# A change to a kernel

A Trainium2 kernel in raw Bass. Each change is traced through the code before it is run; then its result is given, and at the end why.

## The inputs

From the reference program:

~~~python
kernel_name = 'mk_perceiver_d4_seqx_r8_4cad73'
~~~

The reference program's inputs, by name, type and shape:

~~~text
x: float32 [4, 128, 128]
ctx_1024: float32 [4, 2048, 128]
mask_SxS2_bk1: bool [128, 2048]
L0_xattn_Wq: float32 [128, 128]
L0_xattn_bq: float32 [128]
L0_xattn_Wk: float32 [128, 128]
L0_xattn_bk: float32 [128]
L0_xattn_Wv: float32 [128, 128]
L0_xattn_bv: float32 [128]
L0_xattn_Wo: float32 [128, 128]
L0_xattn_bo: float32 [128]
L0_attn_ln_g: float32 [128]
L0_attn_ln_b: float32 [128]
L0_attn_w1_w: float32 [128, 128]
L0_attn_w1_b: float32 [128]
L0_attn_v1_w: float32 [128, 128]
L0_attn_v1_b: float32 [128]
L0_attn_w2_w: float32 [128, 128]
L0_attn_w2_b: float32 [128]
L0_attn_conv_w: float32 [128, 1, 3]
L0_attn_A_log: float32 [128, 16]
L0_attn_D_skip: float32 [128]
L0_attn_W_dt: float32 [128, 128]
L0_attn_b_dt: float32 [128]
L0_attn_W_B: float32 [128, 16]
L0_attn_W_C: float32 [128, 16]
L0_ffn_Wg: float32 [128, 8]
L0_ffn_W1: float32 [8, 128, 512]
L0_ffn_b1: float32 [8, 512]
L0_ffn_W2: float32 [8, 512, 128]
L0_ffn_b2: float32 [8, 128]
L1_xattn_Wq: float32 [128, 128]
L1_xattn_Wk: float32 [128, 128]
L1_xattn_Wv: float32 [128, 128]
L1_xattn_wq_h: float32 [128, 8]
L1_xattn_bq_h: float32 [8]
L1_xattn_wk_h: float32 [128, 8]
L1_xattn_bk_h: float32 [8]
L1_xattn_wv_h: float32 [128, 8]
L1_xattn_bv_h: float32 [8]
L1_xattn_Wo: float32 [128, 128]
L1_attn_Wqkv: float32 [128, 384]
L1_attn_bqkv: float32 [384]
L1_attn_Wproj: float32 [128, 128]
L1_attn_bproj: float32 [128]
L1_ffn_W_base: float32 [128, 128]
L1_ffn_b_base: float32 [128]
L1_ffn_W_enc: float32 [8, 128, 32]
L1_ffn_b_enc: float32 [8, 32]
L1_ffn_W_dec: float32 [8, 32, 128]
L1_ffn_b_dec: float32 [8, 128]
L1_ffn_W_down: float32 [8, 128, 64]
L1_ffn_b_down: float32 [8, 64]
L1_ffn_W_up: float32 [8, 64, 128]
L1_ffn_b_up: float32 [8, 128]
L1_ffn_connected_idx: int32 [8]
L2_xattn_Wq: float32 [128, 128]
L2_xattn_bq: float32 [128]
L2_xattn_Wk: float32 [128, 128]
L2_xattn_bk: float32 [128]
L2_xattn_Wv: float32 [128, 128]
L2_xattn_bv: float32 [128]
L2_attn_W_in: float32 [128, 128]
L2_attn_b_in: float32 [128]
L2_attn_B_mat: float32 [128, 16]
L2_attn_C_mat: float32 [16, 128]
L2_attn_W_B: float32 [128, 128]
L2_attn_b_B: float32 [128]
L2_attn_W_D: float32 [128, 128]
L2_attn_b_D: float32 [128]
L2_attn_W_out: float32 [128, 128]
L2_attn_b_out: float32 [128]
L2_attn_W_ig: float32 [128, 16]
L2_attn_b_ig: float32 [16]
L2_attn_W_fg: float32 [128, 16]
L2_attn_b_fg: float32 [16]
L2_attn_gamma: float32 [128]
L2_attn_beta: float32 [128]
L2_ffn_gate_w: float32 [16, 128]
L2_ffn_w1: float32 [16, 128, 512]
L2_ffn_w2: float32 [16, 512, 128]
L3_xattn_g_norm: float32 [128]
L3_xattn_null_kv: float32 [2, 64]
L3_xattn_Wq: float32 [128, 1024]
L3_xattn_Wkv: float32 [128, 2048]
L3_xattn_q_scale: float32 [64]
L3_xattn_k_scale: float32 [64]
L3_xattn_Wout: float32 [1024, 128]
L3_xattn_g_out: float32 [128]
L3_attn_Wq: float32 [128, 128]
L3_attn_Wk: float32 [128, 128]
L3_attn_Wv: float32 [128, 128]
L3_attn_Wfc: float32 [128, 128]
L3_attn_bfc: float32 [128]
L3_attn_gamma: float32 [128]
L3_attn_beta: float32 [128]
L3_ffn_input_ids: int32 [2, 64]
L3_ffn_gate_w: float32 [16, 128]
L3_ffn_gate_b: float32 [16]
L3_ffn_w13: float32 [16, 128, 128]
L3_ffn_w2: float32 [16, 128, 64]
L3_ffn_w13_s: float32 [128, 128]
L3_ffn_w2_s: float32 [128, 64]
~~~

## The kernel

This version passes the check below. Parts that the changes do not touch are left out, as marked.

~~~python
from contextlib import ExitStack
import concourse.bass as bass
import concourse.mybir as mybir
import numpy as np
F32 = mybir.dt.float32
I32 = mybir.dt.int32
U8 = mybir.dt.uint8
ALU = mybir.AluOpType
ACT = mybir.ActivationFunctionType
AX = mybir.AxisListType
P = 128
B = 4
T = B * P
S = 2048
NK = B * S
H = 16
HD = P // H
DH = 64
# ... lines 19 to 21 left out
KEY_TILES = S // P
# ... lines 23 to 29 left out
    def sends(self, signal):
        self.made[signal] = self.made.get(signal, 0) + 1
        return 1
    def sent(self, signal):
        return self.made[signal]
# ... lines 35 to 60 left out
def build(nc, d, cols, rows):
    with ExitStack() as ctx:
# ... lines 63 to 65 left out
        def sem(name):
            if name not in made:
                made[name] = ctx.enter_context(nc.semaphore(name))
            return made[name]
# ... lines 70 to 75 left out
        CK = sb("CK", [P, B * KEY_TILES, P])
        ARENA = sb("ARENA", [P, 18432])
# ... lines 78 to 90 left out
        WK = sb("WK", [P, H * DH])
# ... lines 92 to 96 left out
        PSUM = ctx.enter_context(nc.psum_tensor("PSUM", [P, 8, 512], F32))
# ... lines 98 to 100 left out
        def w(name, rows_=P):
            part, at, n = cols[name]
            return {"a": WA, "b": WB, "c": WC}[part][0:rows_, at:at + n]
# ... lines 104 to 106 left out
        def bank(k, rows_=P):
            return PSUM[0:rows_, k, :]
# ... lines 109 to 117 left out
        AC = Engine(nc.scalar)
        DV = Engine(nc.vector)
        PO = Engine(nc.gpsimd)
        mm, tp = nc.tensor.matmul, nc.tensor.transpose
        act, ve = nc.scalar.activation, nc.vector
# ... lines 123 to 134 left out
        PTL = ARENA[:, 12288:14336].rearrange("p (t n) -> p t n", t=KEY_TILES)
# ... lines 136 to 189 left out
        PR = ARENA[:, 12288:16384].rearrange("p (k n) -> p k n", k=2)
# ... lines 191 to 194 left out
        L9INV, OT8 = W8[:, 0:1024], W8[:, 1024:2048]
        PN = SPENT[:, 0:2048]
        KEEP_T = [KEYS[:, 0, :], KEYS[:, 1, :], W8[:, 512:1024], W8[:, 1024:1536]]
        KSQ = [W8[:, 1536:2048], HT[:, :], QT[:, :], OT[:, :], HN[:, :, :].rearrange("p b f -> p (b f)"),
               ACC[:, :, :].rearrange("p b f -> p (b f)")]
        NRM = TMP
        SCR, NKH, QSS = (SPENT[:, k:k + 64] for k in (4096, 4160, 4224))
        NSS, TOP, LOW, SHIFT, SCRC, NKC = (SPENT[:, k:k + 1] for k in range(4416, 4422))
        OAT = ACC
        GROUPS = NK // 512
        TILES = NK // P
        N8, SLOTS = 16, 16 * CAPACITY
        HALF = SLOTS // 2
        PAIRS8 = N8 // 2
        PW = 2 * FC * CAPACITY
        E8 = [ARENA[:, 14336 + e * NW:14336 + (e + 1) * NW] if e < 4 else
              ARENA[:, 4096 + (e - 4) * NW:4096 + (e - 3) * NW] if e < 14 else
              W8[:, (e - 14) * NW:(e - 13) * NW] for e in range(N8)]
        PLACED = SPARE[:, 0:B * SLOTS]
        PLACED_T = ARENA[0:CAPACITY, 0:4 * T].rearrange("p (k n) -> p k n", k=4)
        HID8 = SPARE[:, 2560:2560 + PAIRS8 * PW]
        XD = ARENA[:, 2048:2048 + SLOTS]
        OS = ARENA[0:CAPACITY, 2688:2688 + 4 * P].rearrange("p (k n) -> p k n", k=2)
        KT3 = KS[:, 0:512]
        V3 = ARENA[:, 0:512].rearrange("p (b f) -> p b f", b=B)
        HP = ARENA[:, 0:1024].rearrange("p (k n) -> p k n", k=2)
        TG = ARENA[:, 1024:2048].rearrange("p (k n) -> p k n", k=2)
        PAIRS = 9
        E11 = ARENA[:, 2048:2048 + PAIRS * 3 * P].rearrange("p (k n) -> p k n", k=PAIRS)
        PICK2 = ARENA[0:16, 2048 + PAIRS * 3 * P:2048 + PAIRS * 3 * P + 16 * DH]
        def key_plan(n0):
            plan, n, added = [], n0, n0 // 4
            for g in range(16):
                first, second = (3, 2) if g < 8 else (2, 2) if g < 14 else (0, 0)
                halves = list(range(added, n // 4))
                halves = halves[:2 - added % 2]
                turns = [h // 2 for h in (plan[-1][2] if plan else []) if h % 2]
                plan.append((list(range(n, n + first)), list(range(n + first, n + first + second)), halves, turns))
                added, n = added + len(halves), n + first + second
            assert added == n // 4 and not plan[-1][2]
            return plan
        work_v, work_o = {}, {}
        turns = [0]
# ... lines 238 to 253 stand in the diff
            def load(dst, src, signal):
                sync.dma_start(dst, src).then_inc(sem(signal), 16)
            load(X[:, :, :], d["x"], "dma_x")
            load(WA[:, :], d["wa"], "dma_wa")
            for c in range(B):
                load(CT[:, c * S:(c + 1) * S], d["ctxT"][:, c * S:(c + 1) * S], "dma_ctx%d" % c)
            load(WK[:, :], d["wk"], "dma_wk")
            nc.sync.wait_ge(sem("dma_ctx3"), SP.due("dma_ctx3"))
            load(ROWS[:, :], d["rows"].broadcast_to([P, d["rows"].shape[1]]), "dma_rows")
            load(WB[:, :], d["wb"], "dma_wb")
            load(MASK8[:, :], d["mask"], "dma_mask")
            load(IDX[:, :], d["idx"].broadcast_to([P, 8]), "dma_idx")
            load(CK[:, :, :].rearrange("p a b -> p (a b)"), d["l0f_experts"], "dma_experts")
            def keep_keys(n0):
                for n in range(n0, n0 + 64):
                    nc.sync.wait_ge(sem("keys_kept"), n + 1)
                    sync.dma_start(d["keys"][n // 8, :, (n % 8) * 512:(n % 8 + 1) * 512], KEEP_T[n % 4])\
                        .then_inc(sem("dma_keys%d" % (n % 4)), 16)
            keep_keys(0)
            nc.sync.wait_ge(sem("x_ready"), SP.due("x_ready", n=3))
            load(CK[:, :, :], d["ctxk"], "dma_ck")
            keep_keys(64)
            nc.sync.wait_ge(sem("x_ready"), SP.due("x_ready", n=2))
            load(W8[:, :], d["l2f_experts"][:, 14 * NW:16 * NW], "dma_moe8_early")
            load(ARENA[:, 14336:14336 + 4 * NW], d["l2f_experts"][:, 0:4 * NW], "dma_moe8_early")
            nc.sync.wait_ge(sem("x_ready"), SP.due("x_ready", n=2))
            load(ARENA[:, 4096:4096 + 4 * NW], d["l2f_experts"][:, 4 * NW:8 * NW], "dma_moe8")
            load(ARENA[:, 4096 + 4 * NW:4096 + 10 * NW], d["l2f_experts"][:, 8 * NW:14 * NW], "dma_moe8_late")
            load(WC, d["wc"], "dma_wc")
            nc.sync.wait_ge(sem("x_ready"), SP.due("x_ready", n=2))
            for k in range(4):
                nc.sync.wait_ge(sem("dma_keys%d" % k), 16 * 32)
            for g in range(GROUPS):
                if g >= 2:
                    nc.sync.wait_ge(sem("l3x_scores"), 8 * (g - 1))
                sync.dma_start(KG[:, g % 2, :, :].rearrange("p c n -> p (c n)"), d["keys"][g]).then_inc(sem("dma_keys_back%d" % (g % 2)), 16)
            nc.sync.wait_ge(sem("x_ready"), SP.due("x_ready"))
            load(ARENA[:, 2048:2048 + d["l3f_experts"].shape[1]], d["l3f_experts"], "dma_experts")
            sync.wait_ge(sem("x_ready"), 12)
            sync.dma_start(d["out"], X[:, :, :]).then_inc(sem("out_written"), 16)
            sync.wait_ge(sem("out_written"), 16)
        @block.gpsimd
        def _(gpsimd):
            def norm_pool():
                nc.gpsimd.wait_ge(sem("variance"), PO.due("variance"))
                nc.gpsimd.tensor_tensor(RSTD[:, :], VE[:, :], MHALF[:, :], ALU.pow).then_inc(sem("rstd"), PO.sends("rstd"))
            nc.gpsimd.memset(MHALF[:, :], -0.5).then_inc(sem("halves"), PO.sends("halves"))
            nc.gpsimd.wait_ge(sem("halves"), 1)
            norm_pool()
            def key_squares(n0):
                for n in range(n0, n0 + 64):
                    nc.gpsimd.wait_ge(sem("keys_kept"), n + 1)
                    if n >= 6:
                        nc.gpsimd.wait_ge(sem("key_squares_added"), (n - 6) // 4 + 1)
                    nc.gpsimd.tensor_tensor(KSQ[n % 6], KEEP_T[n % 4], KEEP_T[n % 4], ALU.mult)\
                        .then_inc(sem("key_squares"), PO.sends("key_squares"))
            key_squares(0)
            nc.gpsimd.wait_ge(sem("x_ready"), PO.due("x_ready"))
            nc.gpsimd.memset(CB[:, :, 0:P + 2:P + 1], 0.0).then_inc(sem("l0a_pads"), PO.sends("l0a_pads"))
            norm_pool()
            norm_pool()
            for half in range(2):
                nc.gpsimd.wait_ge(sem("l0a_decay"), PO.due("l0a_decay"))
                cut = DA.rearrange("p (n t) -> p n t", t=P)[:, :, 0:1]
                nc.gpsimd.memset(cut, 0.0).then_inc(sem("l0a_decay_cut"), PO.sends("l0a_decay_cut"))
            norm_pool()
            norm_pool()
            norm_pool()
            key_squares(64)
            norm_pool()
            norm_pool()
            norm_pool()
            norm_pool()
            norm_pool()
            nc.gpsimd.wait_ge(sem("l3x_null_square"), PO.due("l3x_null_square"))
# ... lines 329 to 335 stand in the diff
                nc.gpsimd.wait_ge(sem("l3x_probs"), PO.due("l3x_probs", n=2))
                nc.gpsimd.tensor_tensor(LS[b % 2], LS[b % 2], PR[:, t % 2, :], ALU.add)\
                    .then_inc(sem("l3x_summed"), PO.sends("l3x_summed"))
                nc.gpsimd.wait_ge(sem("l3x_summed"), PO.sent("l3x_summed"))
            norm_pool()
            norm_pool()
            norm_pool()
            norm_pool()
        @block.scalar
        def _(scalar):
            def turn_act(dst, scale=1.0, bias=0.0):
                nc.scalar.wait_ge(sem("turned"), AC.due("turned"))
                act(dst[:, :], bank(0), ACT.Identity, scale=scale, bias=bias).then_inc(sem("turned_kept"), AC.sends("turned_kept"))
            def keep_keys(units):
                for n in units:
                    nc.scalar.wait_ge(sem("key_rows"), n + 1)
                    if n >= 4:
                        nc.scalar.wait_ge(sem("key_squares"), n - 3)
                        nc.scalar.wait_ge(sem("dma_keys%d" % (n % 4)), 16 * (n // 4))
                    act(KEEP_T[n % 4], bank(5 + 2 * (n % 2)), ACT.Copy).then_inc(sem("keys_kept"), AC.sends("keys_kept"))
            def keep_norms(halves):
                for h in halves:
                    if h % 2:
                        nc.scalar.wait_ge(sem("key_squares_added"), h + 1)
                        if h // 2:
                            nc.scalar.wait_ge(sem("key_norms_turned"), h // 2)
                        act(NRM[:, :], bank(0), ACT.Copy).then_inc(sem("key_norms_kept"), AC.sends("key_norms_kept"))
            def keep_norm_rows(groups):
                for g in groups:
                    nc.scalar.wait_ge(sem("key_norms_turned"), g + 1)
                    src = PSUM[:, 0, :].rearrange("p (t j r) -> p (t j) r", t=4, j=4)[:, :, 0:4]
                    act(RK[:, g, :].rearrange("p (a r) -> p a r", r=4), src, ACT.Copy)\
                        .then_inc(sem("key_norm_rows"), AC.sends("key_norm_rows"))
            def core_act(groups, scale, plan=None):
                for g in range(groups):
                    first, second, halves, turned = plan[g] if plan else ([], [], [], [])
                    nc.scalar.wait_ge(sem("scores_shifted"), AC.due("scores_shifted"))
                    act(SX[:, g % 2, :], SX[:, g % 2, :], ACT.Exp, scale=scale).then_inc(sem("probs"), AC.sends("probs"))
                    keep_norm_rows(turned)
                    keep_keys(first)
# ... lines 376 to 379 left out
                    act(PT[:, g % 2, :], bank(3 + g % 2), ACT.Copy).then_inc(sem("pt_ready"), AC.sends("pt_ready"))
                    keep_norms(halves)
                    keep_keys(second)
            def long_act(scale, masked):
# ... lines 384 to 389 left out
                for b in range(B):
                    for c in range(4):
                        nc.scalar.wait_ge(sem("long_turned"), AC.due("long_turned"))
                        act(PTL[:, 4 * c:4 * c + 4, :], bank4(4 + c % 2), ACT.Copy).then_inc(sem("long_pt"), AC.sends("long_pt"))
# ... lines 394 to 396 left out
                    act(ZT[:, b * P:(b + 1) * P], PSUM[:, 6, 0:P], ACT.Copy).then_inc(sem("long_z_kept"), AC.sends("long_z_kept"))
# ... lines 398 to 426 left out
            for half in range(2):
                if half:
                    nc.scalar.wait_ge(sem("l0a_scan"), AC.due("l0a_scan"))
                for n in range(8):
                    last = act(DA[:, n * 512:(n + 1) * 512], DT, ACT.Exp, scale=ANEG[:, half * 8 + n:half * 8 + n + 1])
# ... lines 432 to 437 left out
            for e in range(N2):
                if e == 2:
                    nc.scalar.wait_ge(sem("gates_turned"), AC.due("gates_turned"))
                    act(GT[0:8, :], bank(6, 8), ACT.Copy).then_inc(sem("gates_kept"), AC.sends("gates_kept"))
# ... lines 442 to 452 left out
            act(TMP[:, :], bank(5), ACT.Copy).then_inc(sem("q_rows_kept"), AC.sends("q_rows_kept"))
            long_act(1.0, True)
            turn_act(OT)
            def pieces_act(dst):
                for j in range(0, H, 2):
                    nc.scalar.wait_ge(sem("pieces_even"), AC.due("pieces_even"))
                    act(dst[0:HD, :].rearrange("p (t j) -> p t j", j=H)[:, :, j], bank(3 + j % 4, HD), ACT.Copy)\
# ... lines 460 to 500 left out
            for s in range(2):
                nc.scalar.wait_ge(sem("l2f_part"), AC.due("l2f_part"))
                act(XD[:, s * HALF:(s + 1) * HALF], PSUM[:, 1 + s, 0:HALF], ACT.Copy)\
# ... lines 504 to 510 left out
            for g in range(PAIRS8):
# ... lines 512 to 514 left out
                    nc.scalar.wait_ge(sem("l2f_combined"), due)
                act(OS[:, g % 2, :], PSUM[0:CAPACITY, 5 + g % 2, 0:2 * P], ACT.Copy)\
                    .then_inc(sem("l2f_part_kept"), AC.sends("l2f_part_kept"))
                if g + 2 < PAIRS8:
                    hidden(g + 2)
            turn_act(HT, scale=w("l3x_gn"))
            for b in range(B):
                nc.scalar.wait_ge(sem("l3x_q"), AC.due("l3x_q"))
                due = AC.due("l3x_squares_summed", lag=2)
                if due is not None:
                    nc.scalar.wait_ge(sem("l3x_squares_summed"), due)
                src = PSUM[:, 2 * b:2 * b + 2, :].rearrange("p c n -> p (c n)")
                act(Q2[:, b % 2, :], src, ACT.Square).then_inc(sem("l3x_squares"), AC.sends("l3x_squares"))
            nc.scalar.wait_ge(sem("l3x_squares_ready"), AC.due("l3x_squares_ready"))
            act(QSS, QSS, ACT.Sqrt).then_inc(sem("l3x_norms"), AC.sends("l3x_norms"))
            nc.scalar.wait_ge(sem("l3x_scales"), AC.due("l3x_scales"))
            for b in range(B):
                nc.scalar.wait_ge(sem("l3x_q_turned"), AC.due("l3x_q_turned"))
                act(QSC[:, :, b * P:(b + 1) * P], PSUM[:, 2 * b:2 * b + 2, :].rearrange("p k (c n) -> p (k c) n", n=P),
                    ACT.Identity, scale=SCRC).then_inc(sem("l3x_q_scaled"), AC.sends("l3x_q_scaled"))
            nc.scalar.wait_ge(sem("l3x_null_scores"), AC.due("l3x_null_scores"))
            act(PN, PSUM[:, 2:6, :].rearrange("p c n -> p (c n)"), ACT.Exp, bias=SHIFT).then_inc(sem("l3x_null"), AC.sends("l3x_null"))
            def probs(t, half):
                nc.scalar.wait_ge(sem("l3x_scores_taken"), AC.due("l3x_scores_taken", n=2))
                p = PR[:, t % 2, half * 1024:(half + 1) * 1024]
                act(p, p, ACT.Exp, bias=SHIFT).then_inc(sem("l3x_probs"), AC.sends("l3x_probs"))
            def value_rows(t):
                nc.scalar.wait_ge(sem("l3x_value_rows"), 2 * t + 2)
                if t >= 2:
                    nc.scalar.wait_ge(sem("l3x_values"), t - 1)
                act(VT[:, t % 2, 512:1024], bank(work_v[2 * t + 1]), ACT.Copy)\
                    .then_inc(sem("l3x_last_values_kept"), AC.sends("l3x_last_values_kept"))
            value_rows(0)
            probs(0, 0)
            probs(0, 1)
            for t in range(TILES):
                if t and t % KEY_TILES == 0:
                    nc.scalar.wait_ge(sem("l3x_values"), t)
                    nc.scalar.wait_ge(sem("l3x_out_kept"), t // KEY_TILES - 1)
                    act(OT8, PSUM[:, 6:8, :].rearrange("p c n -> p (c n)"), ACT.Copy).then_inc(sem("l3x_o_kept"), AC.sends("l3x_o_kept"))
                if t + 1 < TILES:
# ... lines 556 to 564 stand in the diff
            turn_act(HT)
            nc.scalar.wait_ge(sem("l3a_qk"), AC.due("l3a_qk"))
            act(QT[:, :], bank(5), ACT.Copy).then_inc(sem("l3a_qk_kept"), AC.sends("l3a_qk_kept"))
            nc.scalar.wait_ge(sem("l3a_qk"), AC.due("l3a_qk"))
            act(KT3, bank(6), ACT.Copy).then_inc(sem("l3a_qk_kept"), AC.sends("l3a_qk_kept"))
            core_act(1, P ** -0.5)
            turn_act(OT, scale=w("l3a_gamma"), bias=w("l3a_beta"))
            turn_act(HT)
            nc.scalar.wait_ge(sem("logits"), AC.due("logits", n=3))
            act(LG, PSUM[:, 5, 0:64], ACT.Tanh, scale=0.5).then_inc(sem("l3f_scores"), AC.sends("l3f_scores"))
            def tanh(p):
                k = p % 2
                nc.scalar.wait_ge(sem("l3f_up"), AC.due("l3f_up"))
                due = AC.due("l3f_h", lag=2)
                if due is not None:
                    nc.scalar.wait_ge(sem("l3f_h"), due)
                act(TG[:, k, :], bank(1 + 2 * k), ACT.Tanh, scale=0.5).then_inc(sem("l3f_tanh"), AC.sends("l3f_tanh"))
            tanh(0)
            tanh(1)
            nc.scalar.wait_ge(sem("gates_turned"), AC.due("gates_turned"))
            act(GT[0:16, :], bank(6, 16), ACT.Copy).then_inc(sem("gates_kept"), AC.sends("gates_kept"))
            for p in range(2, PAIRS):
                tanh(p)
        @block.vector
        def _(vector):
            def norm_dve(src, turned=True):
                for b in range(B):
                    last = ve.bn_stats(ST[:, b, :], src[:, b, :])
                last.then_inc(sem("dve_step"), DV.sends("dve_step"))
                nc.vector.wait_ge(sem("dve_step"), DV.sent("dve_step"))
                for b in range(B):
                    last = ve.bn_aggr(MV[:, b, :], ST[:, b, :])
                last.then_inc(sem("dve_step"), DV.sends("dve_step"))
                nc.vector.wait_ge(sem("dve_step"), DV.sent("dve_step"))
                ve.tensor_scalar(VE[:, :], MV[:, :, 1], EPS, None, ALU.add).then_inc(sem("variance"), DV.sends("variance"))
                nc.vector.wait_ge(sem("rstd"), DV.due("rstd"))
                for b in range(B):
                    last = ve.tensor_scalar(HN[:, b, :], src[:, b, :], MV[:, b, 0:1], RSTD[:, b:b + 1],
                                            ALU.subtract, ALU.mult)
                signal = "tokens_ready" if turned else "dve_step"
                last.then_inc(sem(signal), DV.sends(signal))
# ... lines 606 to 609 left out
                last.then_inc(sem("dve_step"), DV.sends("dve_step"))
                nc.vector.wait_ge(sem("dve_step"), DV.sent("dve_step"))
                for b in range(B):
                    last = ve.bn_aggr(MV[:, b, :], ST[:, b, :])
                last.then_inc(sem("dve_step"), DV.sends("dve_step"))
                nc.vector.wait_ge(sem("dve_step"), DV.sent("dve_step"))
                ve.tensor_scalar(VE[:, :], MV[:, :, 1], EPS, None, ALU.add).then_inc(sem("variance"), DV.sends("variance"))
                nc.vector.wait_ge(sem("rstd"), DV.due("rstd"))
                ve.tensor_copy(RFIRST[:, :], RSTD[:, :]).then_inc(sem("dve_step"), DV.sends("dve_step"))
                nc.vector.wait_ge(sem("dve_step"), DV.sent("dve_step"))
                ve.tensor_tensor(VE[:, :], MV[:, :, 1], RFIRST[:, :], ALU.mult).then_inc(sem("dve_step"), DV.sends("dve_step"))
                nc.vector.wait_ge(sem("dve_step"), DV.sent("dve_step"))
                ve.tensor_tensor(VE[:, :], VE[:, :], RFIRST[:, :], ALU.mult).then_inc(sem("dve_step"), DV.sends("dve_step"))
                nc.vector.wait_ge(sem("dve_step"), DV.sent("dve_step"))
                ve.tensor_scalar(VE[:, :], VE[:, :], EPS, None, ALU.add).then_inc(sem("variance"), DV.sends("variance"))
                nc.vector.wait_ge(sem("rstd"), DV.due("rstd"))
                ve.tensor_tensor(RFIRST[:, :], RFIRST[:, :], RSTD[:, :], ALU.mult).then_inc(sem("dve_step"), DV.sends("dve_step"))
                nc.vector.wait_ge(sem("dve_step"), DV.sent("dve_step"))
# ... lines 628 to 633 left out
                ve.tensor_tensor(X[:, :, :], X[:, :, :], over(bias_row, B), ALU.add).then_inc(sem("dve_step"), DV.sends("dve_step"))
                nc.vector.wait_ge(sem("dve_step"), DV.sent("dve_step"))
# ... lines 636 to 639 left out
            def core_dve(groups, causal=None):
# ... lines 641 to 650 left out
                        ve.tensor_tensor(sx, s, over(causal, 4), ALU.add).then_inc(sem("dve_step"), DV.sends("dve_step"))
                        nc.vector.wait_ge(sem("dve_step"), DV.sent("dve_step"))
                        ve.tensor_reduce(MX[:, g % 2, :], sx, AX.X, ALU.max).then_inc(sem("dve_step"), DV.sends("dve_step"))
                        nc.vector.wait_ge(sem("dve_step"), DV.sent("dve_step"))
# ... lines 655 to 657 left out
                        ve.tensor_reduce(MX[:, g % 2, :], s, AX.X, ALU.max).then_inc(sem("dve_step"), DV.sends("dve_step"))
                        nc.vector.wait_ge(sem("dve_step"), DV.sent("dve_step"))
# ... lines 660 to 672 left out
                ve.reciprocal(L_INV[:, 0:4 * groups], L_SUM[:, 0:4 * groups]).then_inc(sem("dve_step"), DV.sends("dve_step"))
                nc.vector.wait_ge(sem("dve_step"), DV.sent("dve_step"))
# ... lines 675 to 704 left out
                .then_inc(sem("dve_step"), DV.sends("dve_step"))
            nc.vector.wait_ge(sem("dve_step"), DV.sent("dve_step"))
            ve.scalar_tensor_tensor(out=conv, in0=CB[:, :, 1:P + 1], scalar=w("l0a_conv")[:, 1:2], in1=conv,
                                    op0=ALU.mult, op1=ALU.add).then_inc(sem("dve_step"), DV.sends("dve_step"))
            nc.vector.wait_ge(sem("dve_step"), DV.sent("dve_step"))
# ... lines 710 to 720 left out
                .then_inc(sem("dve_step"), DV.sends("dve_step"))
            nc.vector.wait_ge(sem("dve_step"), DV.sent("dve_step"))
# ... lines 723 to 726 left out
                .then_inc(sem("dve_step"), DV.sends("dve_step"))
            nc.vector.wait_ge(sem("dve_step"), DV.sent("dve_step"))
# ... lines 729 to 735 left out
            ve.tensor_tensor(DTU, DT, U, ALU.mult).then_inc(sem("dve_step"), DV.sends("dve_step"))
            nc.vector.wait_ge(sem("dve_step"), DV.sent("dve_step"))
            for half in range(2):
                for n in range(8):
                    nc.vector.wait_ge(sem("l0a_bc"), DV.due("l0a_bc"))
                    if half:
                        nc.vector.wait_ge(sem("l0a_added"), DV.due("l0a_added"))
                    ve.tensor_tensor(DBU[:, n * 512:(n + 1) * 512], bank(SPREAD_BANKS[(n + half * 16) % 6]), DTU, ALU.mult)\
# ... lines 744 to 748 left out
                for n in range(8):
                    nc.vector.wait_ge(sem("l0a_bc"), DV.due("l0a_bc"))
                    ve.tensor_tensor(DBU[:, n * 512:(n + 1) * 512], HS[:, n * 512:(n + 1) * 512],
                                     bank(SPREAD_BANKS[(n + 8 + half * 16) % 6]), ALU.mult)\
# ... lines 753 to 755 left out
                .then_inc(sem("dve_step"), DV.sends("dve_step"))
            nc.vector.wait_ge(sem("dve_step"), DV.sent("dve_step"))
# ... lines 758 to 763 left out
            ve.tensor_copy(LG[:, 0:32], PSUM[:, 5, 0:32]).then_inc(sem("dve_step"), DV.sends("dve_step"))
            nc.vector.wait_ge(sem("dve_step"), DV.sent("dve_step"))
# ... lines 766 to 769 left out
            last.then_inc(sem("dve_step"), DV.sends("dve_step"))
            nc.vector.wait_ge(sem("dve_step"), DV.sent("dve_step"))
# ... lines 772 to 775 left out
                .then_inc(sem("dve_step"), DV.sends("dve_step"))
            nc.vector.wait_ge(sem("dve_step"), DV.sent("dve_step"))
            nc.vector.wait_ge(sem("gate_exp"), DV.due("gate_exp"))
            ve.tensor_tensor(gx, gx, lg, ALU.mult).then_inc(sem("dve_step"), DV.sends("dve_step"))
            nc.vector.wait_ge(sem("dve_step"), DV.sent("dve_step"))
            ve.tensor_reduce(GS, gx, AX.X, ALU.add).then_inc(sem("dve_step"), DV.sends("dve_step"))
            nc.vector.wait_ge(sem("dve_step"), DV.sent("dve_step"))
            ve.reciprocal(GS, GS).then_inc(sem("dve_step"), DV.sends("dve_step"))
            nc.vector.wait_ge(sem("dve_step"), DV.sent("dve_step"))
# ... lines 785 to 787 left out
            ve.memset(EACC[:, :, :], 0.0).then_inc(sem("dve_step"), DV.sends("dve_step"))
            nc.vector.wait_ge(sem("dve_step"), DV.sent("dve_step"))
# ... lines 790 to 792 left out
                    ve.tensor_tensor(X[:, :, :], X[:, :, :], bank4(7), ALU.add).then_inc(sem("dve_step"), DV.sends("dve_step"))
                    nc.vector.wait_ge(sem("dve_step"), DV.sent("dve_step"))
# ... lines 795 to 804 left out
            ve.tensor_copy(NEG, MASK8[:, :]).then_inc(sem("dve_step"), DV.sends("dve_step"))
            nc.vector.wait_ge(sem("dve_step"), DV.sent("dve_step"))
            ve.tensor_scalar(KEEP, NEG, -1.0, 1.0, ALU.mult, ALU.add).then_inc(sem("dve_step"), DV.sends("dve_step"))
            nc.vector.wait_ge(sem("dve_step"), DV.sent("dve_step"))
            ve.tensor_scalar(NEG, NEG, MASKED, None, ALU.mult).then_inc(sem("dve_step"), DV.sends("dve_step"))
            nc.vector.wait_ge(sem("dve_step"), DV.sent("dve_step"))
# ... lines 811 to 819 left out
                    .then_inc(sem("dve_step"), DV.sends("dve_step"))
                nc.vector.wait_ge(sem("dve_step"), DV.sent("dve_step"))
                ve.tensor_tensor(s, s, NEG, ALU.add).then_inc(sem("dve_step"), DV.sends("dve_step"))
# ... lines 823 to 829 left out
            ve.reciprocal(LINV, LSUM).then_inc(sem("dve_step"), DV.sends("dve_step"))
# ... lines 831 to 933 left out
            ve.reciprocal(LINV, LSUM).then_inc(sem("dve_step"), DV.sends("dve_step"))
# ... lines 935 to 972 left out
            def block9_scales_dve():
# ... lines 974 to 999 left out
                ve.reciprocal(RK[:, :, :], RK[:, :, :]).then_inc(sem("dve_step"), DV.sends("dve_step"))
# ... lines 1001 to 1028 left out
            ve.reciprocal(GS, GS).then_inc(sem("dve_step"), DV.sends("dve_step"))
# ... lines 1030 to 1043 left out
                                               in1=X[:, b, :], op0=ALU.mult, op1=ALU.add)
            last.then_inc(sem("x_ready"), DV.sends("x_ready"))
            nc.vector.wait_ge(sem("x_ready"), DV.sent("x_ready"))
            norm_twice_dve()
            q4 = QN.rearrange("p b (h e) -> p b h e", h=H)
            for b in range(B):
                nc.vector.wait_ge(sem("l3x_squares"), DV.due("l3x_squares"))
                ve.tensor_reduce(QSS[:, b * H:(b + 1) * H], Q2[:, b % 2, :].rearrange("p (h e) -> p h e", h=H),
                                 AX.X, ALU.add)\
                    .then_inc(sem("l3x_squares_summed"), DV.sends("l3x_squares_summed"))
            nc.vector.wait_ge(sem("l3x_squares_summed"), DV.sent("l3x_squares_summed"))
            ve.tensor_scalar(QSS, QSS, 1e-24, None, ALU.max).then_inc(sem("l3x_squares_ready"), DV.sends("l3x_squares_ready"))
            nc.vector.wait_ge(sem("l3x_squares_ready"), DV.sent("l3x_squares_ready"))
            nc.vector.wait_ge(sem("l3x_norms"), DV.due("l3x_norms"))
            ve.reciprocal(QSS, QSS).then_inc(sem("dve_step"), DV.sends("dve_step"))
            nc.vector.wait_ge(sem("dve_step"), DV.sent("dve_step"))
            for b in range(B):
                q = PSUM[:, 2 * b:2 * b + 2, :].rearrange("p c (h e) -> p (c h) e", e=DH)
                ve.tensor_tensor(q4[:, b, :, :], q, each(QSS[:, b * H:(b + 1) * H], DH), ALU.mult)\
                    .then_inc(sem("l3x_q_rows"), DV.sends("l3x_q_rows"))
            def scale(t, q):
                k = t % 2
                if q % 2 == 0:
                    nc.vector.wait_ge(sem("l3x_scores"), 2 * t + q // 2 + 1)
                if q == 0:
                    if t >= 2:
                        nc.vector.wait_ge(sem("l3x_values"), t - 1)
                        nc.vector.wait_ge(sem("l3x_summed"), t - 1)
                r, i = q // 2, q % 2
                rk = RK[:, t // 4, :].rearrange("p (t j x) -> p t j x", t=4, j=4)[:, t % 4, :, 2 * r + i]
                ve.tensor_tensor(PR[:, k, q * 512:(q + 1) * 512].rearrange("p (j n) -> p j n", j=4),
                                 PSUM[:, 2 + q, :].rearrange("p (j n) -> p j n", j=4), each(rk, P), ALU.mult)\
                    .then_inc(sem("l3x_scores_taken"), DV.sends("l3x_scores_taken"))
            def value_rows(t):
                nc.vector.wait_ge(sem("l3x_value_rows"), 2 * t + 1)
                if t >= 2:
                    nc.vector.wait_ge(sem("l3x_values"), t - 1)
                ve.tensor_copy(VT[:, t % 2, 0:512], bank(work_v[2 * t]))\
                    .then_inc(sem("l3x_first_values_kept"), DV.sends("l3x_first_values_kept"))
            def begin_sums(b):
                if b >= 2:
# ... lines 1085 to 1108 stand in the diff
            value_rows(0)
            nc.vector.wait_ge(sem("l3x_null"), DV.due("l3x_null"))
            begin_sums(0)
            for q in range(4):
                scale(0, q)
# ... lines 1114 to 1136 stand in the diff
            ve.tensor_tensor(ACC[:, :, :], HN[:, :, :], over(row("l3x_go"), B), ALU.mult)\
                .then_inc(sem("dve_step"), DV.sends("dve_step"))
            nc.vector.wait_ge(sem("dve_step"), DV.sent("dve_step"))
            ve.tensor_tensor(X[:, :, :], X[:, :, :], ACC[:, :, :], ALU.add).then_inc(sem("x_ready"), DV.sends("x_ready"))
            nc.vector.wait_ge(sem("x_ready"), DV.sent("x_ready"))
            norm_dve(X)
            lift_dve(row("l3a_bfc"))
            nc.vector.wait_ge(sem("v_rows"), DV.due("v_rows"))
            ve.tensor_copy(V3, bank4(7)).then_inc(sem("v_kept"), DV.sends("v_kept"))
            nc.vector.wait_ge(sem("v_kept"), DV.sent("v_kept"))
            core_dve(1, w("causal"))
            nc.vector.wait_ge(sem("values_summed"), DV.due("values_summed"))
            ve.tensor_tensor(ACC[:, :, :], bank4(6), each(L_INV[:, 0:B], P), ALU.mult)\
                .then_inc(sem("dve_step"), DV.sends("dve_step"))
            nc.vector.wait_ge(sem("dve_step"), DV.sent("dve_step"))
            ve.tensor_tensor(ACC[:, :, :], ACC[:, :, :], V3, ALU.add).then_inc(sem("dve_step"), DV.sends("dve_step"))
            nc.vector.wait_ge(sem("dve_step"), DV.sent("dve_step"))
            norm_dve(ACC)
            tail_dve()
            norm_dve(X)
            nc.vector.wait_ge(sem("l3f_scores"), DV.due("l3f_scores"))
            lg = LG.rearrange("p (b e) -> p b e", b=B)
            gx = GX.rearrange("p (b e) -> p b e", b=B)
            ve.tensor_scalar(LG, LG, 0.5, 0.5, ALU.mult, ALU.add).then_inc(sem("dve_step"), DV.sends("dve_step"))
            nc.vector.wait_ge(sem("dve_step"), DV.sent("dve_step"))
            ve.tensor_tensor(gx, lg, over(row("l3f_gb"), B), ALU.add).then_inc(sem("dve_step"), DV.sends("dve_step"))
            nc.vector.wait_ge(sem("dve_step"), DV.sent("dve_step"))
            for b in range(B):
                last = ve.max(M8[:, b, :], gx[:, b, :])
            last.then_inc(sem("dve_step"), DV.sends("dve_step"))
            nc.vector.wait_ge(sem("dve_step"), DV.sent("dve_step"))
            ve.tensor_tensor(gx, gx, M8[:, :, 3:4].broadcast_to([P, B, 16]), ALU.is_ge)\
                .then_inc(sem("dve_step"), DV.sends("dve_step"))
            nc.vector.wait_ge(sem("dve_step"), DV.sent("dve_step"))
            ve.tensor_tensor(lg, lg, gx, ALU.mult).then_inc(sem("dve_step"), DV.sends("dve_step"))
            nc.vector.wait_ge(sem("dve_step"), DV.sent("dve_step"))
            ve.tensor_reduce(GS, lg, AX.X, ALU.add).then_inc(sem("dve_step"), DV.sends("dve_step"))
            nc.vector.wait_ge(sem("dve_step"), DV.sent("dve_step"))
            ve.reciprocal(GS, GS).then_inc(sem("dve_step"), DV.sends("dve_step"))
            nc.vector.wait_ge(sem("dve_step"), DV.sent("dve_step"))
# ... lines 1177 to 1206 left out
        def _(tensor):
# ... lines 1208 to 1222 left out
            def add_squares(halves):
                for h in halves:
# ... lines 1225 to 1227 left out
                    for j in range(4):
                        last = mm(PSUM[32 * j:32 * j + 32, 0, :], w("l3x_pick")[:, 32 * (h % 2):32 * (h % 2) + 32],
                                  KSQ[(4 * h + j) % 6], start=h % 2 == 0, stop=h % 2 == 1, skip_group_check=True)
# ... lines 1231 to 1262 left out
            def long_pe(rows_, masked):
# ... lines 1264 to 1269 left out
                for b in range(B):
# ... lines 1271 to 1292 left out
                    for t in range(KEY_TILES):
                        last = mm(PSUM[:, 6, 0:P], CK[:, b * KEY_TILES + t, :], PTL[:, t, :],
                                  start=t == 0, stop=t == KEY_TILES - 1)
# ... lines 1296 to 1346 left out
            def add_state(half, n):
                nc.tensor.wait_ge(sem("l0a_bc_taken"), 16 * half + 8 + n + 1)
                mm(bank(1), ident, DBU[:, n * 512:(n + 1) * 512], start=half == 0 and n == 0,
                    stop=half == 1 and n == 7, skip_group_check=True)\
                    .then_inc(sem("l0a_added"), PE.sends("l0a_added"))
            for half in range(2):
                for k in range(22 * half, 16 * half + 14):
                    spread(k)
                for n in range(8):
                    add_state(half, n)
                    if 16 * half + 14 + n < 32:
                        spread(16 * half + 14 + n)
# ... lines 1359 to 1474 left out
            mm(PSUM[:, 5, 0:32], w("ones"), SM[:, 0:32], start=True, stop=True).then_inc(sem("l1f_loss"), PE.sends("l1f_loss"))
            nc.tensor.wait_ge(sem("l1f_losses"), PE.due("l1f_losses"))
            for b in range(B):
                sl = slice(b * P, (b + 1) * P)
# ... lines 1479 to 1506 left out
            for b in range(B):
                sl = slice(b * P, (b + 1) * P)
# ... lines 1509 to 1515 left out
            for b in range(B):
                for c in range(b + 1):
                    last = mm(PSUM[:, 6, b * 16:(b + 1) * 16], w("upto") if c == b else w("ones"),
# ... lines 1519 to 1553 left out
            def combine(g):
                nc.tensor.wait_ge(sem("l2f_turned_kept"), 2 * g + 2)
                nc.tensor.wait_ge(sem("l2f_part_kept"), 2 + g + 1)
                for i in range(2):
                    for b in range(B):
                        last = mm(PSUM[:, 7, b * P:(b + 1) * P], PLACED_T[:, 2 * (g % 2) + i, b * P:(b + 1) * P],
                                  OS[:, g % 2, i * P:(i + 1) * P], start=g == 0 and i == 0 and b == 0,
                                  stop=g == PAIRS8 - 1 and i == 1, skip_group_check=True)
# ... lines 1562 to 1579 left out
            freed = [None, None]
            def take(k):
                if freed[k] is not None:
                    nc.tensor.wait_ge(sem(freed[k][0]), freed[k][1])
            def value_rows(t, half):
                k = work_v[2 * t + half]
                take(k)
                mm(bank(k), CT[:, t * P:(t + 1) * P], w("l3x_Wv")[:, half * 512:(half + 1) * 512], start=True, stop=True)\
                    .then_inc(sem("l3x_value_rows"), PE.sends("l3x_value_rows"))
                freed[k] = (("l3x_first_values_kept", "l3x_last_values_kept")[half], t + 1)
# ... lines 1590 to 1601 left out
            freed[0] = freed[1] = ("l3x_q_scaled", 1)
            value_rows(0, 0)
            value_rows(0, 1)
            nc.tensor.wait_ge(sem("l3x_q_scaled"), B)
            nc.tensor.wait_ge(sem("l3x_null_key"), PE.due("l3x_null_key"))
            for b in range(B):
                for q in range(4):
                    r = DH * (q % 2)
                    c0 = 4 * (q // 2)
                    last = mm(PSUM[32 * b:32 * b + 32, 2 + q, :], NKH[r:r + DH, 0:32], QSC[r:r + DH, c0:c0 + 4, b * P:(b + 1) * P],
                              start=True, stop=True)
            last.then_inc(sem("l3x_null_scores"), PE.sends("l3x_null_scores"))
            nc.tensor.wait_ge(sem("l3x_null"), PE.due("l3x_null"))
            def scores(t):
                b, g = t // KEY_TILES, t // 4
                if t % 4 == 0:
                    nc.tensor.wait_ge(sem("dma_keys_back%d" % (g % 2)), 16 * (g // 2 + 1))
                for half in range(2):
                    if t:
                        nc.tensor.wait_ge(sem("l3x_scores_taken"), 4 * (t - 1) + 2 * half + 2)
                    for j in range(4):
                        c = 4 * half + j
                        for i in range(2):
                            last = mm(PSUM[:, 2 + 2 * half + i, j * P:(j + 1) * P],
                                      KG[DH * i:DH * (i + 1), g % 2, c, (t % 4) * P:(t % 4 + 1) * P],
                                      QSC[DH * i:DH * (i + 1), c, b * P:(b + 1) * P], start=True, stop=True)
                    last.then_inc(sem("l3x_scores"), PE.sends("l3x_scores"))
            def null_values(b):
                if b:
                    nc.tensor.wait_ge(sem("l3x_o_kept"), b)
                for q in range(4):
                    i = q % 2
                    mm(PSUM[DH * i:DH * (i + 1), 6 + q // 2, :], w("l3x_nvr")[32 * b:32 * b + 1, :],
                       PN[32 * b:32 * b + 1, q * 512:(q + 1) * 512], start=True, stop=False, skip_group_check=True)
            def values(t):
                nc.tensor.wait_ge(sem("l3x_probs"), 2 * t + 2)
                nc.tensor.wait_ge(sem("l3x_first_values_kept"), t + 1)
                nc.tensor.wait_ge(sem("l3x_last_values_kept"), t + 1)
                for c in range(8):
                    for i in range(2):
                        at = ((c // 4) * 2 + i) * 512 + (c % 4) * P
                        last = mm(PSUM[DH * i:DH * (i + 1), 6 + c // 4, (c % 4) * P:(c % 4 + 1) * P],
                                  VT[:, t % 2, (2 * c + i) * DH:(2 * c + i + 1) * DH], PR[:, t % 2, at:at + P],
# ... lines 1645 to 1694 stand in the diff
            nc.tensor.wait_ge(sem("turned_kept"), PE.due("turned_kept"))
            mm(bank(5), w("l3a_Wq"), HT[:, :], start=True, stop=True).then_inc(sem("l3a_qk"), PE.sends("l3a_qk"))
            mm(bank(6), w("l3a_Wk"), HT[:, :], start=True, stop=True).then_inc(sem("l3a_qk"), PE.sends("l3a_qk"))
            for b in range(B):
                last = mm(PSUM[:, 7, b * P:(b + 1) * P], hT(b), w("l3a_Wv"), start=True, stop=True)
            last.then_inc(sem("v_rows"), PE.sends("v_rows"))
            nc.tensor.wait_ge(sem("l3a_qk_kept"), PE.due("l3a_qk_kept", n=2))
            nc.tensor.wait_ge(sem("v_kept"), PE.due("v_kept"))
            core_pe(1, lambda g, j: QT[:, j * P:(j + 1) * P], lambda g, j: KT3[:, j * P:(j + 1) * P],
                    lambda g, j: V3[:, j, :], lambda g, j: PSUM[:, 6, j * P:(j + 1) * P])
            turn_pe()
            nc.tensor.wait_ge(sem("turned_kept"), PE.due("turned_kept"))
            tail_pe(w("l3a_Wfc"))
            turn_pe()
            nc.tensor.wait_ge(sem("turned_kept"), PE.due("turned_kept"))
            logits_pe(w("l3f_WgT"), 16)
            nc.tensor.wait_ge(sem("dma_experts"), PE.due("dma_experts"))
            def up(p):
                k = p % 2
                due = PE.due("l3f_h", lag=2)
                if due is not None:
                    nc.tensor.wait_ge(sem("l3f_h"), due)
                for c in range(2):
                    last = mm(bank(1 + 2 * k + c), E11[:, p, c * P:(c + 1) * P], HT[:, :], start=True, stop=True)
                last.then_inc(sem("l3f_up"), PE.sends("l3f_up"))
            def gate(p):
                if p < PAIRS - 1:
                    mm(bank(5 + p % 2), PICK2[:, p * P:(p + 1) * P], GT[0:16, :], start=True, stop=True)\
                        .then_inc(sem("l3f_gate"), PE.sends("l3f_gate"))
            def down(p):
                nc.tensor.wait_ge(sem("l3f_h"), p + 1)
                rows_ = P if p < PAIRS - 1 else DH
                for b in range(B):
                    last = mm(PSUM[:, 7, b * P:(b + 1) * P], HP[0:rows_, p % 2, b * P:(b + 1) * P],
                              E11[0:rows_, p, 2 * P:3 * P], start=p == 0 and b == 0, stop=p == PAIRS - 1, skip_group_check=True)
                last.then_inc(sem("l3f_down"), PE.sends("l3f_down"))
            up(0)
            up(1)
            nc.tensor.wait_ge(sem("gates_ready"), PE.due("gates_ready"))
            for b in range(B):
# ... lines 1735 to 1753 left out
def lay_out(i):
# ... lines 1755 to 1758 left out
    a = [("ident", eye), ("ones", np.ones((P, P), np.float32)),
# ... lines 1760 to 1765 left out
    b = [("causal", np.where(k[:, None] >= k[None], 0.0, FAR).astype(np.float32)),
# ... lines 1767 to 1797 left out
         ("l3x_pick", np.stack([(k[:, None] // DH + 2 * r == np.arange(32)[None]) for r in range(2)], 1).reshape(P, 64).astype(np.float32)),
# ... lines 1799 to 1801 left out
    cc = [("l3x_Wq", i["L3_xattn_Wq"]),
          ("l3x_Wv", wkv[:, H * DH:]),
# ... lines 1804 to 1821 left out
    arrays["wk"] = c(wkv[:, :H * DH])
# ... lines 1823 to 1835 left out
    for p in range(9):
        for q in range(2):
# ... lines 1838 to 1840 left out
            pairs[p, :, q * DH:(q + 1) * DH] = w13e[:DH].T
            pairs[p, :, P + q * DH:P + (q + 1) * DH] = w13e[DH:].T
            pairs[p, q * DH:(q + 1) * DH, 2 * P:] = w2e.T
    pick = np.repeat(np.eye(P, 16, dtype=np.float32), DH, axis=1)
# ... lines 1845 to 1858 left out
~~~

## The check

Each version is built for the chip and then run in the instruction-level simulator with its race detector on. The run must end, and the outputs must be finite and agree with the reference within bounds. A version can fail by a data race, a semaphore race, a deadlock, NaN or inf, wrong values, a read of memory that it has not written, or a refusal by the build. The simulator fills memory that was never written with NaN and refuses most reads of bytes that still belong to an earlier tile.

## Change 1, to the kernel above

~~~diff
--- before.py
+++ after.py
@@ -238,16 +238,15 @@
         def turn_of(table, at):
             table[at] = turns[0] % 2
             turns[0] += 1
-        OUT_AT = 7
         turn_of(work_v, 0)
         turn_of(work_v, 1)
         for t in range(TILES):
-            if t > OUT_AT and t % KEY_TILES == OUT_AT:
+            if t > 1 and t % KEY_TILES == 1:
                 turn_of(work_o, t // KEY_TILES - 1)
             if t + 1 < TILES:
                 turn_of(work_v, 2 * t + 2)
                 turn_of(work_v, 2 * t + 3)
-        work_o[B - 1] = 2
+        turn_of(work_o, B - 1)
         block = ctx.enter_context(nc.Block())
         @block.sync
         def _(sync):
@@ -329,7 +328,7 @@
             nc.gpsimd.tensor_tensor(NSS, NSS, MHALF[:, 0:1], ALU.pow).then_inc(sem("l3x_null_rnorm"), PO.sends("l3x_null_rnorm"))
             norm_pool()
             norm_pool()
-            for t in range(TILES - 1):
+            for t in range(TILES):
                 b = t // KEY_TILES
                 if t % KEY_TILES == 0:
                     nc.gpsimd.wait_ge(sem("l3x_l_begun"), PO.due("l3x_l_begun"))
@@ -556,9 +555,6 @@
                     probs(t + 1, 0)
                     value_rows(t + 1)
                     probs(t + 1, 1)
-                if t and t % KEY_TILES == 0:
-                    nc.scalar.wait_ge(sem("l3x_l"), t // KEY_TILES)
-                    act(L9INV, PSUM[:, 0:2, :].rearrange("p c n -> p (c n)"), ACT.Copy).then_inc(sem("l3x_l_kept"), AC.sends("l3x_l_kept"))
             nc.scalar.wait_ge(sem("l3x_values"), TILES)
             nc.scalar.wait_ge(sem("l3x_out_kept"), B - 1)
             act(OT8, PSUM[:, 6:8, :].rearrange("p c n -> p (c n)"), ACT.Copy).then_inc(sem("l3x_o_kept"), AC.sends("l3x_o_kept"))
@@ -1085,24 +1081,13 @@
                     nc.vector.wait_ge(sem("l3x_l"), b - 1)
                 ve.tensor_scalar(LS[b % 2], PN, w("l3x_first")[:, b:b + 1], None, ALU.mult)\
                     .then_inc(sem("l3x_l_begun"), DV.sends("l3x_l_begun"))
-            def invert_sums(b, k):
-                if k == 0:
-                    nc.vector.wait_ge(sem("l3x_l_kept"), b + 1)
-                ve.reciprocal(L9INV[:, k * 256:(k + 1) * 256], L9INV[:, k * 256:(k + 1) * 256])\
-                    .then_inc(sem("dve_step"), DV.sends("dve_step"))
-            def scale_out(b):
-                nc.vector.wait_ge(sem("dve_step"), DV.sent("dve_step"))
+            def finish_sums(b):
+                nc.vector.wait_ge(sem("l3x_l"), b + 1)
+                ve.reciprocal(L9INV[:, 0:512], bank(0))
+                ve.reciprocal(L9INV[:, 512:1024], bank(1)).then_inc(sem("l3x_l_kept"), DV.sends("l3x_l_kept"))
+                nc.vector.wait_ge(sem("l3x_l_kept"), DV.sent("l3x_l_kept"))
                 nc.vector.wait_ge(sem("l3x_o_kept"), b + 1)
                 ve.tensor_tensor(OT8, OT8, L9INV, ALU.mult).then_inc(sem("l3x_o_ready"), DV.sends("l3x_o_ready"))
-            def finish_last():
-                nc.vector.wait_ge(sem("l3x_l"), B)
-                nc.vector.wait_ge(sem("l3x_o_kept"), B)
-                for k in range(2):
-                    half = slice(k * 512, (k + 1) * 512)
-                    ve.reciprocal(L9INV[:, half], bank(k)).then_inc(sem("dve_step"), DV.sends("dve_step"))
-                    nc.vector.wait_ge(sem("dve_step"), DV.sent("dve_step"))
-                    ve.tensor_tensor(OT8[:, half], OT8[:, half], L9INV[:, half], ALU.mult)\
-                        .then_inc(sem("l3x_o_ready"), DV.sends("l3x_o_ready"))
             def finish_out(b):
                 nc.vector.wait_ge(sem("l3x_out"), b + 1)
                 ve.tensor_copy(OAT[:, b, :], PSUM[:, work_o[b], 0:P]).then_inc(sem("l3x_out_kept"), DV.sends("l3x_out_kept"))
@@ -1114,23 +1099,21 @@
             for t in range(TILES):
                 more = t + 1 < TILES
                 begins = more and (t + 1) % KEY_TILES == 0
-                b, k = t // KEY_TILES - 1, t % KEY_TILES
+                ends = t and t % KEY_TILES == 0
                 if more:
                     scale(t + 1, 0)
                     scale(t + 1, 1)
-                if t > OUT_AT and t % KEY_TILES == OUT_AT:
-                    finish_out(t // KEY_TILES - 1)
+                if t and t % KEY_TILES == 1:
+                    finish_out(t // KEY_TILES - 1) if t > 1 else None
                 if more:
                     value_rows(t + 1)
                     scale(t + 1, 2)
                     scale(t + 1, 3)
                 if begins:
                     begin_sums((t + 1) // KEY_TILES)
-                if b >= 0 and 1 <= k <= 4:
-                    invert_sums(b, k - 1)
-                if b >= 0 and k == 5:
-                    scale_out(b)
-            finish_last()
+                if ends:
+                    finish_sums(t // KEY_TILES - 1)
+            finish_sums(B - 1)
             finish_out(B - 1)
             nc.vector.wait_ge(sem("l3x_out_kept"), DV.sent("l3x_out_kept"))
             norm_dve(OAT, turned=False)
@@ -1645,50 +1628,39 @@
                                   start=False, stop=t % KEY_TILES == KEY_TILES - 1, skip_group_check=True)
                 last.then_inc(sem("l3x_values"), PE.sends("l3x_values"))
             def finish_sums(b):
-                end = b == B - 1
-                nc.tensor.wait_ge(sem("l3x_summed"), KEY_TILES * (b + 1) - end)
+                nc.tensor.wait_ge(sem("l3x_summed"), KEY_TILES * (b + 1))
                 take(0)
                 take(1)
                 for q in range(4):
                     i = q % 2
                     last = mm(PSUM[DH * i:DH * (i + 1), q // 2, :], w("ones")[:, 0:DH], LS[b % 2][:, q * 512:(q + 1) * 512],
-                              start=True, stop=not end, skip_group_check=True)
-                if end:
-                    for q in range(4):
-                        i = q % 2
-                        last = mm(PSUM[DH * i:DH * (i + 1), q // 2, :], w("ones")[:, 0:DH],
-                                  PR[:, (TILES - 1) % 2, q * 512:(q + 1) * 512], start=False, stop=True, skip_group_check=True)
+                              start=True, stop=True)
                 last.then_inc(sem("l3x_l"), PE.sends("l3x_l"))
                 freed[0] = freed[1] = ("l3x_l_kept", b + 1)
             def finish_out(b):
                 k = work_o[b]
-                if b < B - 1:
-                    take(k)
-                else:
-                    nc.tensor.wait_ge(sem("l3x_scores_taken"), 4 * TILES)
+                take(k)
+                nc.tensor.wait_ge(sem("l3x_o_ready"), b + 1)
                 for c in range(8):
-                    if c % 4 == 0:
-                        nc.tensor.wait_ge(sem("l3x_o_ready"), b + 1 + (b == B - 1 and c == 4))
                     last = mm(PSUM[:, k, 0:P], OT8[:, c * P:(c + 1) * P], w("l3x_Wout")[:, c * P:(c + 1) * P],
                               start=c == 0, stop=c == 7)
                 last.then_inc(sem("l3x_out"), PE.sends("l3x_out"))
-                if b < B - 1:
-                    freed[k] = ("l3x_out_kept", b + 1)
+                freed[k] = ("l3x_out_kept", b + 1)
             scores(0)
             for t in range(TILES):
                 more = t + 1 < TILES
                 if more:
                     scores(t + 1)
-                if t > OUT_AT and t % KEY_TILES == OUT_AT:
+                if t > 1 and t % KEY_TILES == 1:
                     finish_out(t // KEY_TILES - 1)
+                if t % KEY_TILES == 0:
+                    null_values(t // KEY_TILES)
+                values(t)
                 if more:
                     value_rows(t + 1, 0)
                     value_rows(t + 1, 1)
                 if t and t % KEY_TILES == 0:
                     finish_sums(t // KEY_TILES - 1)
-                if t % KEY_TILES == 0:
-                    null_values(t // KEY_TILES)
-                values(t)
             finish_sums(B - 1)
             finish_out(B - 1)
             turn_pe()
~~~

### Trace

1. The hunks in order.
   - Bank planning: `OUT_AT` goes. `work_o` takes its turn at `t % KEY_TILES == 1`, and the last `work_o` alternates over banks 0/1 instead of bank 2.
   - Pool: the sum loop runs over 64 tiles instead of 63, touching `LS`, `PR` and `l3x_summed`.
   - Scalar: the copy of banks 0/1 into `L9INV` that sent `l3x_l_kept` goes.
   - Vector functions: `invert_sums`, `scale_out` and `finish_last` become one `finish_sums(b)`, which reads banks 0/1 directly and sends `l3x_l_kept` and `l3x_o_ready`.
   - Vector loop: `finish_out` is at t%16==1 and `finish_sums` at t%16==0, with the last of each after the loop.
   - Tensor: `finish_sums` loses the extra `PR` term and waits for 16(b+1). `finish_out` always uses `take` and one `l3x_o_ready` wait. `null_values` and `values(t)` move ahead of `value_rows(t + 1)` and `finish_sums`.

2. Bank plan. KEY_TILES = 16 and TILES = 64. The turns give v0=0, v1=1 and so on, even indices in bank 0, up to v34=0, v35=1 (tile 17, set at t=16). At t=17, `work_o[0]`=0, then v36=1, v37=0 (tile 18). Does the tensor queue consume turns in that order? At t=17 it runs `finish_out(0)` and then `value_rows(18, 0/1)`, which matches. At t=33 and t=49 the parity flips again the same way, and `work_o[3]` is last in both places. The two halves of a tile always lie in different banks, so the vector and scalar copies of one tile never share one.

3. Ordinary trip, t=5. Can moving `values(t)` ahead of `value_rows(t + 1)` block?
   - Tensor: scores(6), values(5), value_rows(6).
   - `values(5)` waits `l3x_probs` 12 and both kept signals at 6. These come from scalar and vector work on tile 5, done in their trip t=4.
   - Vector in trip 5 begins with scale(6,0): it waits `l3x_scores` 13, `l3x_values` 5 and `l3x_summed` 5. `scores(6)`, `values(4)` and Pool tile 4 satisfy those.
   - Vector `value_rows(6)` then waits for the tensor engine, which depends only on tile 5. Scalar `value_rows(6)` sits between the two `probs(6, …)` and has the same dependence.
   
   No cycle exists. `VT[:, 0]` for tile 6 is overwritten only after `l3x_values` reaches 5, so `values(4)` has read it.

4. Boundary trip t=16.
   - Scalar waits `l3x_values` 16 and `l3x_out_kept` 0, copies banks 6/7 to `OT8`, `l3x_o_kept`=1, then probs(17,0), value_rows(17), probs(17,1).
   - Tensor runs scores(17), whose waits on `l3x_scores_taken` 66 and 68 come from scale(16,·). `null_values(1)` waits `l3x_o_kept` 1, so banks 6/7 are not overwritten early. Then values(16) and value_rows(17).
   - `finish_sums(0)` waits `l3x_summed` 16, and `take` waits first and last kept at 18.
   - Vector trip 16 does scale(17,0/1), value_rows(17), scale(17,2/3), and only then `finish_sums(0)`, which waits `l3x_l` 1. Kept 18 therefore arrives before that wait, and the scalar one arrives in its trip 16.
   
   `l3x_l` goes to 1 and the circle stays open.

5. Trip t=17.
   - Tensor: scores(18) waits `l3x_scores_taken` 70 and 72, sent by scale(17,·) before the vector `finish_sums(0)`. `finish_out(0)` takes bank 0 via `l3x_l_kept` 1 and waits `l3x_o_ready` 1; both come from the vector's trip 16. Then values(17). value_rows(18,0) goes to bank 1 with `l3x_l_kept` 1; value_rows(18,1) goes to bank 0 with `l3x_out_kept` 1.
   - Vector: scale(18,0) waits `l3x_scores` 37, `l3x_values` 17 and `l3x_summed` 17, all from tile 16 work. `finish_out(0)` waits `l3x_out` 1, already issued by the tensor queue ahead of value_rows(18), then sends `l3x_out_kept`; `value_rows(18)` follows.
   
   The only wait of the tensor engine on that copy is after `l3x_out`. It does not lock.

6. PSUM sharing in banks 0/1. Could a write meet the new vector reciprocals? `ve.reciprocal(L9INV[:, 0:512], bank(0))` has no increment; the second has `l3x_l_kept`. The Trainium skill describes the vector queue as strict FIFO, with a flush between operations, and the increment fires on completion of the second. The next writers of banks 0 and 1 (`finish_out(0)` and value_rows(18,0)) both wait for `l3x_l_kept`. Scalar's last read of those banks, tile 17, is covered by the `take` before the sum matmuls. The reciprocals start after `l3x_l`, sent by the last of four matmuls; matmuls complete in program order. No collision is available.

7. The matmuls of `finish_sums`: `start=True, stop=True` on partitions 0:64 and 64:128 of banks 0 and 1. Does one clear another? The Trainium skill's PSUM page puts the zero region at one bank by the written quadrants, so the four regions are disjoint. The open sums in banks 6/7 are in other banks. Each matmul is a complete group of 512 columns, so dropping `skip_group_check` leaves nothing open.

8. `L9INV` and `OT8` hazards. `L9INV` is written by the reciprocals, then `nc.vector.wait_ge(sem("l3x_l_kept"), DV.sent("l3x_l_kept"))` stands before the multiply, so the same-engine read-after-write is waited for. The scalar sender is removed, so vector is the sole printed sender and its count is 1..4. Rewriting `L9INV` for b=1 follows `l3x_l` 2, which the tensor engine sends after waiting `l3x_o_ready` 1: the old read is over. `OT8` is rewritten by scalar at t=32 after `l3x_out_kept` 1, hence after the output matmuls read it. PSUM source and SBUF destination are legal for VectorE in fp32. The first reciprocal fully writes `W8[:, 0:512]`, and the second the rest, before the multiply.

9. `LS` and Pool. `begin_sums(2)` at t=31 waits `l3x_l` 1 and `begin_sums(3)` at t=47 waits 2; tensor sends those at t=16 and t=32, well before. Pool tile 63 waits `l3x_probs` at 128 in total, which 64 tiles of two provide, and adds to `LS[1]`. `finish_sums(3)` waits `l3x_summed` 64, exactly what 64 increments reach. The removed `PR` matmul is replaced by this add, so the denominator still contains tile 63 once.

10. The tail.
    - Tensor after values(63): kept 64 on both banks, sums, `l3x_l`=4. Then `finish_out(3)` takes `l3x_l_kept` 4 and waits `l3x_o_ready` 4.
    - Vector `finish_sums(3)` waits `l3x_l` 4 and `l3x_o_kept` 4. Scalar's final copy needs `l3x_values` 64 and `l3x_out_kept` 3, the latter sent at vector t=49.
    - `finish_out(3)` copies from bank `work_o[3]`, `l3x_out_kept`=4, and the printed wait on it precedes `norm_dve(OAT, turned=False)`.
    
    `l3x_o_ready` is now four single increments against waits 1 to 4, so the former 4/5 pair leaves no stale threshold. `x_ready` and the DMA counts are untouched.

11. Leftover names: every printed use of `OUT_AT`, `invert_sums`, `scale_out` and `finish_last` is removed. The lines left out around the tensor helpers (1590 to 1601) precede the sums and lie outside the diff.

12. Weighing: no fault survived. The riskiest new access is the direct vector read of banks 0 and 1 while value rows for tile 18 want the same banks. It is closed by `freed[0] = freed[1] = ("l3x_l_kept", b + 1)` with the increment on the second reciprocal. The change costs overlap, since the tensor engine stalls at t=17, but the forecast is that it runs and agrees with the reference.

Verdict before the run: it passes the check (chance of passing: 95 in 100).

### Result

The version passed the check. It also gave the right result on a Trainium2 chip.

## Why change 1 passed

A near version deadlocked:

~~~text
DeadlockException: Deadlock detected!
simulate(): machine quiescent with 41 timeline(s) still parked — deadlock:
  Core 0: DVE waits for PE, PE waits for DVE.
  Core 0: DVE is stuck at I-4008 (EventSemaphore, just before kernel.py:1077): l3x_value_rows (Sem200
~~~

From that version to this one:

~~~diff
--- before.py
+++ after.py
@@ -1654,6 +1654,4 @@
                 if t > 1 and t % KEY_TILES == 1:
                     finish_out(t // KEY_TILES - 1)
-                if t and t % KEY_TILES == 0:
-                    finish_sums(t // KEY_TILES - 1)
                 if t % KEY_TILES == 0:
                     null_values(t // KEY_TILES)
@@ -1662,4 +1660,6 @@
                     value_rows(t + 1, 0)
                     value_rows(t + 1, 1)
+                if t and t % KEY_TILES == 0:
+                    finish_sums(t // KEY_TILES - 1)
             finish_sums(B - 1)
             finish_out(B - 1)
~~~

The likeliest place to break was the first group boundary, t=16. Vector runs `value_rows(17)` there before `finish_sums(0)`, so `l3x_l_kept` 1 comes only after vector has passed its wait for `l3x_value_rows` 35. The tensor loop must therefore issue tile 17's value rows before its own sums claim both work banks through `freed[0] = freed[1] = ("l3x_l_kept", b + 1)`. It does: `value_rows(t + 1, 0)` and `value_rows(t + 1, 1)` stand ahead of `finish_sums(t // KEY_TILES - 1)`. The sums then wait only for `l3x_summed` 16 and the kept signals at 18, which Pool, vector and scalar send without needing the sums.

The near version ran the sums first. Its `value_rows(17, 0)` would call `take(0)` and wait for `l3x_l_kept` 1, while vector waits for `l3x_value_rows`. The message shows that pair: "DVE waits for PE, PE waits for DVE", with DVE stuck on `l3x_value_rows`. The trip, t=16, and the tensor-side wait are likely, since the message does not print them.

The rule comes from the code: each engine's program blocks at its wait, and these two waits fed each other. At t=17 the order also holds, because `finish_out(0)` is issued before `value_rows(18, 0)`, and vector copies it before keeping tile 18's rows.

The trace in hindsight. The forecast was right. Step 4 decided it: it placed vector's `value_rows(17)` before its sums and the tensor engine's value rows before `take`, so "the circle stays open"; the near version's deadlock is what the reverse order gives. Step 5 closed the second handover, at t=17. One clause of step 5 is false: `l3x_scores` 37 is not from tile 16 work but from the first half of `scores(18)`. The tensor engine issues that ahead of `finish_out(0)`, so the step's conclusion holds. Step 12 names the bank read as the riskiest access, while the near run points to the order examined in step 4. Step 11 leaves 1590 to 1601 unread and step 7 leans on the dropped `skip_group_check`; the passing run settles both for the simulator, and the reported chip result was also right. The stall at t=17 was not run as a measurement.

To carry over. When a reader of shared PSUM banks moves to another engine, compare the order of that engine's bank consumers with the order in which the tensor engine claims the banks. Walk the first boundary trip with the `take` values.
